# A change to a kernel

A Trainium2 kernel in Tile for eight cores. Each change is traced through the code before it is run; then its result is given, and at the end why.

## The inputs

From the reference program:

~~~python
kernel_name = 'mk_prb_d1_jaxref_r8_6bbae1'
~~~

The reference program's inputs, by name, type and shape, before any split over the cores:

~~~text
L0_attn_x: bfloat16 [32, 256, 128]
L0_attn_Wq: bfloat16 [128, 128]
L0_attn_Wk: bfloat16 [128, 128]
L0_attn_Wv: bfloat16 [128, 128]
L0_attn_Wo: bfloat16 [128, 128]
L0_ffn_ln1_w: bfloat16 [128]
L0_ffn_ln1_b: bfloat16 [128]
L0_ffn_in_proj_w: bfloat16 [384, 128]
L0_ffn_in_proj_b: bfloat16 [384]
L0_ffn_out_proj_w: bfloat16 [128, 128]
L0_ffn_out_proj_b: bfloat16 [128]
L0_ffn_ln2_w: bfloat16 [128]
L0_ffn_ln2_b: bfloat16 [128]
L0_ffn_router_w: bfloat16 [8, 128]
L0_ffn_w1: bfloat16 [8, 128, 256]
L0_ffn_w2: bfloat16 [8, 256, 128]
~~~

## The kernel

This version passes the check below.

~~~python
import ml_dtypes
import numpy as np
import concourse.bass as bass
import concourse.tile as tile
from concourse import mybir
BF = mybir.dt.bfloat16
F32 = mybir.dt.float32
I32 = mybir.dt.int32
ALU = mybir.AluOpType
ACTF = mybir.ActivationFunctionType
AX = mybir.AxisListType
EPS = 1e-5
SH_A = 40.0
SH_B = 32.0
NEG = -30000.0
LIM = 1e32
def input_shard_spec():
    return {}
def _const_table():
    row = np.arange(128)
    ident = np.eye(128, dtype=np.float32)
    pc = ident - 1.0 / 128
    t = row % 32
    s = np.arange(512) % 32
    maskb = np.where(s[None, :] >= t[:, None], 0.0, NEG).astype(np.float32)
    own = (row[:, None] // 32 == np.arange(4)[None, :]).astype(np.float32)
    feat = own * (row[:, None] % 32 < 10)
    m4 = ((row[:, None] % 32) // 8 == np.arange(4)[None, :]).astype(np.float32)
    return np.concatenate([ident, pc, feat, own, m4, maskb], axis=1).astype(ml_dtypes.bfloat16)
def kernel(tc: tile.TileContext, ins: dict, outs: list) -> None:
    nc = tc.nc
    out = outs[0]
    x = ins["L0_attn_x"]
    cbf_d = nc.inline_tensor(_const_table(), name="cbf")
    a_loc = nc.dram_tensor("a_loc", [4, 256, 128], BF, kind="Internal")
    a_all = nc.dram_tensor("a_all", [8, 4, 32, 128], BF, kind="Internal")
    with (
        tc.sbuf_pool(name="cst", bufs=1) as cp,
        tc.sbuf_pool(name="wk", bufs=2) as wp,
        tc.psum_pool(name="ps", bufs=2) as pp,
    ):
        def psm(shape, dt, name):
            return pp.tile(shape, dt, name=name, tag="m", bufs=3)
        def pss(shape, dt, name):
            return pp.tile(shape, dt, name=name, tag="s", bufs=2)
        def psa(shape, dt, name):
            return pp.tile(shape, dt, name=name, tag="a", bufs=1)
        cbf = cp.tile([128, 780], BF, name="cbft")
        wraw = cp.tile([128, 384], BF, name="wraw")
        xa = cp.tile([128, 4, 2, 128], BF, name="xa")
        xb = cp.tile([128, 8, 128], BF, name="xb")
        nc.scalar.dma_start(out=cbf[:, 0:268], in_=cbf_d[:, 0:268])
        pid_s = nc.sync.partition_id()
        nc.gpsimd.dma_start(out=wraw[:, 256:384], in_=ins["L0_attn_Wv"][:, :])
        nc.scalar.dma_start(out=wraw[:, 0:128], in_=ins["L0_attn_Wq"][:, :])
        nc.scalar.dma_start(out=wraw[:, 128:256], in_=ins["L0_attn_Wk"][:, :])
        nc.sync.dma_start(
            out=xa[:, 0, :, :], in_=x[bass.ds(pid_s * 4, 1), :, :].rearrange("o (p c) f -> p (o c) f", c=2))
        nc.sync.dma_start(
            out=xa[:, 1:4, :, :], in_=x[bass.ds(pid_s * 4 + 1, 3), :, :].rearrange("o (p c) f -> p o c f", c=2))
        for j in range(4):
            nc.sync.dma_start(out=xb[32 * j:32 * j + 32, :, :], in_=x[:, bass.ds(pid_s * 32 + j * 8, 8), :])
        ident = cbf[:, 0:128]
        pcen = cbf[:, 128:256]
        selm = cbf[:, 256:264]
        m4 = cbf[:, 264:268]
        maskb = cbf[:, 268:780]
        ipw = cp.tile([128, 3, 128], BF, name="ipw")
        opw = cp.tile([128, 128], BF, name="opw")
        wo = cp.tile([128, 128], BF, name="wo")
        w1 = cp.tile([128, 8, 256], BF, name="w1")
        w2 = cp.tile([128, 16, 128], BF, name="w2")
        vrow = cp.tile([7, 128], BF, name="vrow")
        orow = cp.tile([1, 128], BF, name="orow")
        rw = cp.tile([8, 128], BF, name="rw")
        nc.sync.dma_start(out=ipw[:], in_=ins["L0_ffn_in_proj_w"][:, :].rearrange("(c o) h -> o c h", o=128))
        for i, n in enumerate(("ln1_w", "ln1_b", "ln2_w", "ln2_b")):
            nc.sync.dma_start(out=vrow[i:i + 1, :], in_=ins["L0_ffn_" + n][:].unsqueeze(0))
        nc.sync.dma_start(out=vrow[4:7, :], in_=ins["L0_ffn_in_proj_b"][:].rearrange("(c o) -> c o", o=128))
        nc.sync.dma_start(out=opw[:], in_=ins["L0_ffn_out_proj_w"][:, :])
        nc.sync.dma_start(out=orow[:], in_=ins["L0_ffn_out_proj_b"][:].unsqueeze(0))
        nc.sync.dma_start(out=rw[:], in_=ins["L0_ffn_router_w"][:, :])
        nc.sync.dma_start(out=cbf[:, 268:780], in_=cbf_d[:, 268:780])
        nc.sync.dma_start(out=wo[:], in_=ins["L0_attn_Wo"][:, :])
        for q in range(2):
            nc.sync.dma_start(out=w1[:, 4 * q:4 * q + 4, :], in_=ins["L0_ffn_w1"][4 * q:4 * q + 4, :, :].rearrange("e h f -> h e f"))
        for q in range(2):
            nc.sync.dma_start(
                out=w2[:, 8 * q:8 * q + 8, :],
                in_=ins["L0_ffn_w2"][4 * q:4 * q + 4, :, :].rearrange("e (k f) h -> f (e k) h", f=128),
            )
        tok = cp.tile([128, 4, 2, 48, 32], BF, name="tok")
        onesb = cp.tile([128, 128], BF, name="onesb")
        onesf = cp.tile([128, 1], F32, name="onesf")
        nc.vector.memzero(tok[:, 0, 0, 0:32, :])
        nc.vector.memzero(tok[:, 0, 1, 0:32, :])
        nc.vector.memset(onesb[:], 1.0)
        nc.vector.memset(onesf[:], 1.0)
        vb = cp.tile([128, 8, 16, 9], BF, name="vb")
        for b in range(4):
            if b:
                nc.gpsimd.memzero(tok[:, b, 0, 0:32, :])
                nc.gpsimd.memzero(tok[:, b, 1, 0:32, :])
            for c in range(2):
                nc.gpsimd.memset(tok[:, b, c, 16:32, 10:12], 1.0)
                nc.gpsimd.memset(tok[:, b, c, 32:48, 8:9], 1.0)
        nc.gpsimd.memset(vb[:, :, :, 8:9], 1.0)
        def rsqrt(dst, v, n, name):
            t = cp.tile([128, n], F32, name=name + "t")
            y = cp.tile([128, n], F32, name=name + "y")
            nc.vector.tensor_scalar(out=t[:].bitcast(I32), in0=v.bitcast(I32), scalar1=1, scalar2=None, op0=ALU.arith_shift_right)
            nc.vector.tensor_scalar(out=y[:].bitcast(I32), in0=t[:].bitcast(I32), scalar1=-1, scalar2=0x5F3759DF, op0=ALU.mult, op1=ALU.add)
            for it in range(3):
                nc.vector.scalar_tensor_tensor(out=t[:], in0=y[:], scalar=-0.5, in1=y[:], op0=ALU.mult, op1=ALU.mult)
                nc.vector.tensor_tensor(out=t[:], in0=t[:], in1=v, op=ALU.mult)
                nc.vector.scalar_tensor_tensor(out=dst if it == 2 else y[:], in0=t[:], scalar=1.5, in1=y[:], op0=ALU.add, op1=ALU.mult)
        sta = cp.tile([128, 8, 6], F32, name="sta")
        mva = cp.tile([128, 8, 2], F32, name="mva")
        va = cp.tile([128, 24], F32, name="va")
        ra = cp.tile([128, 24], F32, name="ra")
        def a_stats(i):
            nc.vector.bn_stats(out=sta[:, i, :], in_=xa[:, i // 2, i % 2, :])
            nc.vector.bn_aggr(out=mva[:, i, :], in_=sta[:, i, :])
        a_stats(0)
        a_stats(1)
        nc.vector.tensor_scalar(out=va[:, 0:2], in0=mva[:, 0:2, 1], scalar1=EPS, scalar2=None, op0=ALU.add)
        rsqrt(ra[:, 0:2], va[:, 0:2], 2, "r0")
        wps = psm([128, 384], F32, "wps")
        nc.tensor.matmul(wps[:], lhsT=pcen, rhs=wraw[:], start=True, stop=True)
        wsum = cp.tile([128, 32], F32, name="wsum")
        wv32 = wps[:, 0:256].rearrange("p (h d) -> p h d", d=8)
        nc.vector.tensor_reduce(out=wsum[:], in_=wv32, axis=AX.X, op=ALU.add)
        wcc = cp.tile([128, 32, 8], F32, name="wcc")
        nc.vector.scalar_tensor_tensor(out=wcc[:], in0=wsum[:].unsqueeze(2).to_broadcast([128, 32, 8]), scalar=-0.125,
                                       in1=wv32, op0=ALU.mult, op1=ALU.add)
        whi = cp.tile([128, 384], BF, name="whi")
        wlo = cp.tile([128, 256], BF, name="wlo")
        wccf = wcc[:].rearrange("p h d -> p (h d)")
        nc.vector.tensor_copy(out=whi[:, 0:256], in_=wccf)
        nc.scalar.copy(out=whi[:, 256:384], in_=wps[:, 256:384])
        nc.vector.tensor_tensor(out=wlo[:], in0=wccf, in1=whi[:, 0:256], op=ALU.subtract)
        xta = cp.tile([128, 8, 128], BF, name="xta")
        def a_xt(lo, n):
            tp = psm([128, n, 128], BF, "tpa")
            for i in range(n):
                nc.tensor.transpose(tp[:, i, :], xa[:, (lo + i) // 2, (lo + i) % 2, :], ident)
            nc.scalar.copy(out=xta[:, lo:lo + n, :], in_=tp[:])
        a_xt(0, 2)
        a_xt(2, 4)
        a_xt(6, 2)
        stb = cp.tile([128, 8, 6], F32, name="stb")
        mvb = cp.tile([128, 8, 2], F32, name="mvb")
        xln = cp.tile([128, 8, 128], BF, name="xln")
        xnb = cp.tile([128, 8, 128], F32, name="xnb")
        nmr = cp.tile([128, 8], F32, name="nmr")
        def b_stats(i):
            nc.vector.bn_stats(out=stb[:, i, :], in_=xb[:, i, :])
            nc.vector.bn_aggr(out=mvb[:, i, :], in_=stb[:, i, :])
        def norms():
            vv = mvb[:, :, 1]
            nc.vector.tensor_scalar(out=va[:, 2:8], in0=mva[:, 2:8, 1], scalar1=EPS, scalar2=None, op0=ALU.add)
            nc.vector.tensor_scalar(out=va[:, 8:16], in0=vv, scalar1=EPS, scalar2=None, op0=ALU.add)
            nc.vector.tensor_scalar(out=va[:, 16:24], in0=vv, scalar1=1.0 + EPS, scalar2=EPS * EPS, op0=ALU.mult, op1=ALU.add)
            rsqrt(ra[:, 2:24], va[:, 2:24], 22, "r1")
            nc.vector.scalar_tensor_tensor(out=nmr[:], in0=mvb[:, :, 0], scalar=-1.0, in1=ra[:, 16:24], op0=ALU.mult, op1=ALU.mult)
            for i in range(8):
                if i % 2:
                    nc.scalar.activation(out=xln[:, i, :], in_=xb[:, i, :], func=ACTF.Identity, scale=ra[:, 16 + i:17 + i], bias=nmr[:, i:i + 1])
                else:
                    nc.vector.tensor_scalar(out=xln[:, i, :], in0=xb[:, i, :], scalar1=mvb[:, i, 0:1], scalar2=ra[:, 16 + i:17 + i],
                                            op0=ALU.subtract, op1=ALU.mult)
        def b_xnb(obias):
            for i in range(8):
                nc.gpsimd.tensor_scalar(out=xnb[:, i, :], in0=xb[:, i, :], scalar1=mvb[:, i, 0:1], scalar2=ra[:, 8 + i:9 + i],
                                        op0=ALU.subtract, op1=ALU.mult)
            nc.gpsimd.tensor_tensor(out=xnb[:], in0=xnb[:], in1=obias[:].unsqueeze(1).to_broadcast([128, 8, 128]), op=ALU.add)
        c7 = 1.0 / 7
        sq7 = cp.tile([128, 4, 2, 32], F32, name="sq7")
        def a_qkv(b):
            sq = wp.tile([128, 2, 256], F32, name="sq")
            for c in range(2):
                i = 2 * b + c
                qp = psm([128, 384], F32, "qp")
                nc.tensor.matmul(qp[:], lhsT=xta[:, i, :], rhs=whi[:], start=True, stop=False)
                nc.tensor.matmul(qp[:, 0:256], lhsT=xta[:, i, :], rhs=wlo[:], start=False, stop=True)
                nc.scalar.activation(out=sq[:, c, :], in_=qp[:, 0:256], func=ACTF.Square, scale=ra[:, i:i + 1])
                nc.vector.tensor_scalar(
                    out=tok[:, b, c, :, 0:8], in0=qp[:].rearrange("p (h d) -> p h d", d=8),
                    scalar1=ra[:, i:i + 1], scalar2=None, op0=ALU.mult,
                )
            s7 = sq7[:, b, :, :]
            nc.vector.tensor_reduce(out=s7.rearrange("p c h -> p (c h)"), in_=sq[:].rearrange("p c (h d) -> p (c h) d", d=8), axis=AX.X, op=ALU.add)
            nc.vector.tensor_scalar(out=tok[:, b, :, 16:32, 8], in0=s7[:, :, 16:32], scalar1=c7, scalar2=None, op0=ALU.mult)
            return s7
        mus = cp.tile([128, 4, 4], F32, name="mus")
        def a_mu1(b, s7, eng):
            kvs = psm([128, 16], F32, "kvs")
            for c in range(2):
                nc.tensor.matmul(kvs[:], lhsT=onesb[:], rhs=tok[:, b, c, 16:32, 8], start=(c == 0), stop=(c == 1))
            rk = wp.tile([128, 16], F32, name="rk")
            nc.vector.tensor_scalar(out=rk[:], in0=kvs[:], scalar1=1e-30, scalar2=None, op0=ALU.max)
            nc.vector.reciprocal(out=rk[:], in_=rk[:])
            u = wp.tile([128, 2, 16], F32, name="u")
            w = wp.tile([128, 2, 16], BF, name="w")
            nc.vector.scalar_tensor_tensor(out=u[:], in0=s7[:, :, 16:32], scalar=256.0 / 28.0,
                                           in1=rk[:].unsqueeze(1).to_broadcast([128, 2, 16]), op0=ALU.mult, op1=ALU.mult)
            eng.tensor_scalar(out=u[:], in0=u[:], scalar1=10.0, scalar2=0.1, op0=ALU.min, op1=ALU.max)
            for p in range(5):
                eng.tensor_tensor(out=w[:] if p == 4 else u[:], in0=u[:], in1=u[:], op=ALU.mult)
            nc.vector.tensor_scalar(
                out=tok[:, b, :, 0:16, 8:10], in0=s7[:, :, 0:16].unsqueeze(3).to_broadcast([128, 2, 16, 2]),
                scalar1=c7, scalar2=None, op0=ALU.mult)
            nc.vector.scalar_tensor_tensor(
                out=tok[:, b, :, 16:32, 9], in0=s7[:, :, 16:32], scalar=c7, in1=tok[:, b, :, 16:32, 8],
                op0=ALU.mult, op1=ALU.subtract)
            return w
        def a_mu2(b, w):
            mup = psm([128, 32], F32, "mup")
            for g in range(4):
                for c in range(2):
                    nc.tensor.matmul(
                        mup[:, g * 4:g * 4 + 4],
                        lhsT=tok[:, b, c, 16 + 4 * g:20 + 4 * g, :].rearrange("p h d -> p (h d)"),
                        rhs=w[:, c, 4 * g:4 * g + 4], start=(c == 0), stop=(c == 1))
            for c in range(2):
                nc.tensor.matmul(mup[:, 16:32], lhsT=onesb[:], rhs=w[:, c, :], start=(c == 0), stop=(c == 1))
            mum = wp.tile([128, 2, 4, 4], F32, name="mum")
            nc.vector.tensor_tensor(
                out=mum[:], in0=mup[:].rearrange("p (a g h) -> p a g h", a=2, g=4),
                in1=selm.rearrange("p (a h) -> p a h", a=2).unsqueeze(2).to_broadcast([128, 2, 4, 4]), op=ALU.mult)
            mur = wp.tile([128, 2, 4], F32, name="mur")
            nc.vector.tensor_reduce(out=mur[:], in_=mum[:], axis=AX.X, op=ALU.add)
            nc.vector.reciprocal(out=mur[:, 1, :], in_=mur[:, 1, :])
            mub = wp.tile([128, 4], BF, name="mub")
            nc.vector.tensor_tensor(out=mub[:], in0=mur[:, 0, :], in1=mur[:, 1, :], op=ALU.mult)
            nc.vector.tensor_copy(out=mus[:, b, :], in_=mub[:])
        def a_kt(src, mu, fast=False):
            kt = wp.tile([128, 4, 256], BF, name="kt")
            ktp = psm([128, 4, 256], BF, "ktp")
            for g in range(4):
                for c in range(2):
                    nc.tensor.transpose(ktp[:, g, c * 128:(c + 1) * 128],
                                        src[:, c, 16 + 4 * g:20 + 4 * g, :].rearrange("p h d -> p (h d)"), ident)
            for g in range(4):
                nc.vector.tensor_scalar(out=kt[:, g, :], in0=ktp[:, g, :], scalar1=mu[:, g:g + 1],
                                        scalar2=None, op0=ALU.subtract)
            return kt
        def a_qt(src, eng=None):
            qt = wp.tile([128, 4, 256], BF, name="qt")
            qtp = psm([128, 4, 256], BF, "qtp")
            for g in range(4):
                for c in range(2):
                    nc.tensor.transpose(qtp[:, g, c * 128:(c + 1) * 128],
                                        src[:, c, 4 * g:4 * g + 4, :].rearrange("p h d -> p (h d)"), ident)
            if eng is nc.scalar:
                nc.scalar.copy(out=qt[:], in_=qtp[:])
            else:
                nc.vector.tensor_copy(out=qt[:], in_=qtp[:])
            return qt
        def a_sc(qt, kt, g, hp):
            sp = pss([128, 2, 512], F32, "sp")
            for c in range(2):
                for hh in range(2):
                    r0 = 32 * (2 * hp + hh)
                    nc.tensor.matmul(
                        sp[:, hh, c * 256:(c + 1) * 256],
                        lhsT=kt[r0:r0 + 12, g, c * 128:(c + 1) * 128],
                        rhs=qt[r0:r0 + 12, g, :], start=True, stop=True)
            return sp
        def a_ex(sp, shift):
            pt = wp.tile([128, 2, 512], BF, name="pt", bufs=4)
            nc.scalar.activation(out=pt[:], in_=sp[:], func=ACTF.Exp, scale=0.125, bias=-shift)
            return pt
        def a_av(av, pt, src, g, hp):
            for hh in range(2):
                h = 4 * g + 2 * hp + hh
                for cs in range(2):
                    for c in range(2):
                        nc.tensor.matmul(
                            av[:, cs, h, :],
                            lhsT=pt[:, hh, c * 256 + cs * 128:c * 256 + cs * 128 + 128],
                            rhs=src[:, c, 32 + h, 0:9], start=(c == 0), stop=(c == 1))
        chka = cp.tile([128, 4, 2, 16], F32, name="chka")
        chkb = cp.tile([128, 4, 4, 8], F32, name="chkb")
        def a_norm(av, rc):
            nc.vector.reciprocal(out=rc, in_=av[:, :, :, 8])
            ao = wp.tile([128, 2, 16, 8], BF, name="ao")
            nc.vector.tensor_tensor(out=ao[:], in0=av[:, :, :, 0:8], in1=rc.unsqueeze(3).to_broadcast([128, 2, 16, 8]), op=ALU.mult)
            return ao
        def a_out(ao, dst):
            aop = psm([128, 2, 128], BF, "aop")
            for c in range(2):
                nc.tensor.transpose(aop[:, c, :], ao[:, c, :, :].rearrange("p h d -> p (h d)"), ident)
            aot = wp.tile([128, 2, 128], BF, name="aot")
            nc.vector.tensor_copy(out=aot[:], in_=aop[:])
            yp = psm([128, 2, 128], F32, "yp")
            for c in range(2):
                nc.tensor.matmul(yp[:, c, :], lhsT=aot[:, c, :], rhs=wo[:], start=True, stop=True)
            ya = wp.tile([128, 2, 128], BF, name="ya")
            nc.vector.tensor_copy(out=ya[:], in_=yp[:])
            nc.sync.dma_start(out=dst, in_=ya[:])
        def unsafe_flag(rc, name):
            cm = cp.tile([128, 128], F32, name=name + "cm")
            nc.vector.reciprocal(out=cm[:], in_=rc)
            nc.vector.tensor_tensor(out=cm[:], in0=cm[:], in1=rc, op=ALU.add)
            cs = cp.tile([128, 1], F32, name=name + "cs")
            nc.vector.tensor_reduce(out=cs[:], in_=cm[:], axis=AX.X, op=ALU.add)
            cps = psm([1, 1], F32, name + "cps")
            nc.tensor.matmul(cps[:], lhsT=cs[:], rhs=onesf[:], start=True, stop=True)
            fl = cp.tile([1, 1], I32, name=name + "fl")
            nc.vector.tensor_scalar(out=fl[:], in0=cps[:], scalar1=LIM, scalar2=0.0, op0=ALU.is_le, op1=ALU.is_equal)
            return nc.values_load(fl[0:1, 0:1], min_val=0, max_val=1)
        def a_exact():
            with tc.For_i(0, 4, 1) as bi:
                src = wp.tile([128, 2, 48, 32], BF, name="srcx", bufs=1)
                nc.vector.tensor_copy(out=src[:], in_=tok[:, bass.ds(bi, 1), :, :, :].rearrange("p o c h d -> p (o c) h d"))
                mux = wp.tile([128, 4], F32, name="mux", bufs=1)
                nc.vector.tensor_copy(out=mux[:], in_=mus[:, bass.ds(bi, 1), :].rearrange("p o g -> p (o g)"))
                kt = a_kt(src, mux)
                qt = a_qt(src)
                nm = wp.tile([128, 2, 16], F32, name="nm", bufs=1)
                for g in range(4):
                    for hp in range(2):
                        sp = pss([128, 2, 2, 256], F32, "spx")
                        for cs in range(2):
                            for hh in range(2):
                                r0 = 32 * (2 * hp + hh)
                                nc.tensor.matmul(sp[:, hh, cs, :], lhsT=qt[r0:r0 + 12, g, cs * 128:(cs + 1) * 128],
                                                 rhs=kt[r0:r0 + 12, g, :], start=True, stop=True)
                        h0 = 4 * g + 2 * hp
                        nc.vector.tensor_reduce(out=nm[:, :, h0:h0 + 2].rearrange("p c h -> p h c"), in_=sp[:], axis=AX.X, op=ALU.max)
                nmt = wp.tile([128, 2, 16, 32], BF, name="nmt", bufs=1)
                nc.vector.memzero(nmt[:])
                nc.vector.tensor_scalar(out=nmt[:, :, :, 10], in0=nm[:], scalar1=-1.0, scalar2=None, op0=ALU.mult)
                nc.vector.scalar_tensor_tensor(out=nmt[:, :, :, 11], in0=nm[:], scalar=-1.0, in1=nmt[:, :, :, 10],
                                               op0=ALU.mult, op1=ALU.subtract)
                nmp = psm([128, 4, 256], BF, "nmp")
                for g in range(4):
                    for c in range(2):
                        nc.tensor.transpose(nmp[:, g, c * 128:(c + 1) * 128],
                                            nmt[:, c, 4 * g:4 * g + 4, :].rearrange("p h d -> p (h d)"), ident)
                qt2 = wp.tile([128, 4, 256], BF, name="qt2", bufs=1)
                nc.vector.tensor_tensor(out=qt2[:], in0=nmp[:], in1=qt[:], op=ALU.add)
                av = psa([128, 2, 16, 9], F32, "avx")
                for g in range(4):
                    for hp in range(2):
                        a_av(av, a_ex(a_sc(qt2, kt, g, hp), 0.0), src, g, hp)
                rcx = wp.tile([128, 2, 16], F32, name="rcx", bufs=1)
                a_out(a_norm(av, rcx[:]), a_loc[bass.ds(bi, 1), :, :].rearrange("o (p c) f -> p (o c) f", c=2))
        def b_weights():
            tpw = psm([128, 6, 128], BF, "tpw")
            for i in range(3):
                nc.tensor.transpose(tpw[:, i, :], ipw[:, i, :], ident)
            nc.tensor.transpose(tpw[:, 3, :], opw[:], ident)
            nc.tensor.transpose(tpw[:, 4, 0:8], rw[:], ident[0:8, 0:8])
            nc.tensor.transpose(tpw[:, 5, 0:7], vrow[:], ident[0:7, 0:7])
            wts = cp.tile([128, 4, 128], BF, name="wts")
            nc.vector.tensor_copy(out=wts[:], in_=tpw[:, 0:4, :])
            rwt = cp.tile([128, 8], BF, name="rwt")
            nc.vector.tensor_copy(out=rwt[:], in_=tpw[:, 4, 0:8])
            vecf = cp.tile([128, 8], F32, name="vecf")
            nc.vector.tensor_copy(out=vecf[:, 0:7], in_=tpw[:, 5, 0:7])
            bvrep = cp.tile([128, 128], BF, name="bvrep")
            nc.gpsimd.tensor_copy(out=bvrep[:], in_=vecf[:, 6:7].to_broadcast([128, 128]))
            m4f = cp.tile([128, 4], F32, name="m4f")
            nc.gpsimd.tensor_copy(out=m4f[:], in_=m4)
            obp = psm([128, 128], F32, "obp")
            nc.tensor.matmul(obp[:], lhsT=bvrep[:], rhs=wts[:, 3, :], start=True, stop=False)
            nc.tensor.matmul(obp[:], lhsT=onesb[0:1, :], rhs=orow[:], start=False, stop=True)
            obias = cp.tile([128, 128], F32, name="obias")
            nc.vector.tensor_copy(out=obias[:], in_=obp[:])
            return wts, rwt, vecf, obias, m4f
        xlt = cp.tile([128, 8, 128], BF, name="xlt")
        qtb = cp.tile([128, 1024], BF, name="qtb")
        q4 = cp.tile([128, 4, 1024], BF, name="q4")
        ktb0 = cp.tile([128, 1024], BF, name="ktb0")
        ktb = cp.tile([128, 1024], BF, name="ktb")
        xltf = xlt[:].rearrange("p g t -> p (g t)")
        def b_xt(q, vecf):
            tp = psm([128, 4, 128], BF, "tpb")
            for i in range(4):
                nc.tensor.transpose(tp[:, i, :], xln[:, 4 * q + i, :], ident)
            nc.vector.tensor_scalar(out=xlt[:, 4 * q:4 * q + 4, :], in0=tp[:], scalar1=vecf[:, 0:1], scalar2=vecf[:, 1:2],
                                    op0=ALU.mult, op1=ALU.add)
        def b_qk(q, wts, vecf, m4f):
            sl = slice(512 * q, 512 * q + 512)
            p1 = psm([128, 512], F32, "pq")
            nc.tensor.matmul(p1[:], lhsT=wts[:, 0, :], rhs=xltf[:, sl], start=True, stop=True)
            nc.vector.tensor_scalar(out=qtb[:, sl], in0=p1[:], scalar1=vecf[:, 4:5], scalar2=None, op0=ALU.add)
            for j in range(4):
                nc.vector.tensor_scalar(out=q4[:, j, sl], in0=qtb[:, sl], scalar1=m4f[:, j:j + 1], scalar2=None, op0=ALU.mult)
            p2 = psm([128, 512], F32, "pk")
            nc.tensor.matmul(p2[:], lhsT=wts[:, 1, :], rhs=xltf[:, sl], start=True, stop=True)
            nc.vector.tensor_copy(out=ktb0[:, sl], in_=p2[:])
            k3 = ktb0[:, sl].rearrange("p (n s) -> p n s", s=32)
            nc.gpsimd.tensor_tensor(out=ktb[:, sl].rearrange("p (n s) -> p n s", s=32), in0=k3,
                                    in1=k3[:, :, 0:1].to_broadcast([128, 16, 32]), op=ALU.subtract)
        def b_v(q, wts):
            p3 = psm([128, 4, 16, 8], F32, "pv")
            for i in range(4):
                nc.tensor.matmul(p3[:, i, :, :].rearrange("p h d -> p (h d)"), lhsT=xlt[:, 4 * q + i, :], rhs=wts[:, 2, :], start=True, stop=True)
            nc.vector.tensor_copy(out=vb[:, 4 * q:4 * q + 4, :, 0:8], in_=p3[:])
        oln = cp.tile([128, 8, 128], BF, name="oln")
        def b_sc(kq, qq, rp):
            sb_ = pss([128, 2, 4, 128], F32, "sb")
            for r in range(2):
                nc.tensor.matmul(sb_[:, r, :, :].rearrange("p g c -> p (g c)"), lhsT=ident, rhs=maskb, start=True, stop=False,
                                 skip_group_check=True)
            for g in range(4):
                for r in range(2):
                    r0 = 32 * (2 * rp + r)
                    for j in range(4):
                        n0 = (g * 4 + j) * 32
                        nc.tensor.matmul(
                            sb_[32 * j:32 * j + 32, r, g, :].rearrange("p (h s) -> p h s", h=4),
                            lhsT=kq[r0:r0 + 32, n0:n0 + 32], rhs=qq[r0:r0 + 32, :, n0:n0 + 32],
                            start=False, stop=True, tile_position=(r0, 32 * j), skip_group_check=True)
            return sb_
        def b_av(pb, vq, dst, rc, rp):
            ob = psm([128, 4, 8, 9], F32, "ob")
            for g in range(4):
                for h in range(8):
                    for j in range(4):
                        nc.tensor.matmul(ob[32 * j:32 * j + 32, g, h, :], lhsT=pb[32 * j:32 * j + 32, h // 4, g, h % 4, :],
                                         rhs=vq[32 * j:32 * j + 32, g, 8 * rp + h, :], start=True, stop=True,
                                         tile_position=(32 * j, 32 * j))
            nc.vector.reciprocal(out=rc, in_=ob[:, :, :, 8])
            nc.vector.tensor_tensor(out=dst, in0=ob[:, :, :, 0:8], in1=rc.unsqueeze(3).to_broadcast([128, 4, 8, 8]), op=ALU.mult)
        isq8 = float(1.0 / np.sqrt(8.0))
        def b_ex(sb_):
            pb = wp.tile([128, 2, 4, 4, 32], BF, name="pb")
            nc.scalar.activation(out=pb[:].rearrange("p r g h s -> p (r g h s)"),
                                 in_=sb_[:].rearrange("p r g c -> p (r g c)"), func=ACTF.Exp, scale=isq8, bias=-SH_B)
            return pb
        oln4 = oln[:].rearrange("p g (r h d) -> p g r h d", r=2, d=8)
        def b_exact():
            with tc.For_i(0, 2, 1) as gi:
                kq = wp.tile([128, 512], BF, name="kqx", bufs=1)
                qq = wp.tile([128, 4, 512], BF, name="qqx", bufs=1)
                vq = wp.tile([128, 4, 16, 9], BF, name="vqx", bufs=1)
                nc.vector.tensor_copy(out=kq[:], in_=ktb[:, bass.ds(gi * 512, 512)])
                nc.vector.tensor_copy(out=qq[:], in_=q4[:, :, bass.ds(gi * 512, 512)])
                nc.vector.tensor_copy(out=vq[:], in_=vb[:, bass.ds(gi * 4, 4), :, :])
                for rp in range(2):
                    sb_ = b_sc(kq[:], qq[:], rp)
                    pb = wp.tile([128, 2, 4, 4, 32], BF, name="pb")
                    for r in range(2):
                        s1 = wp.tile([128, 512], F32, name="s1", bufs=1)
                        nc.vector.tensor_copy(out=s1[:], in_=sb_[:, r, :, :].rearrange("p g c -> p (g c)"))
                        s2 = wp.tile([128, 16, 32], F32, name="s2", bufs=1)
                        nc.vector.transpose(out=s2[:].rearrange("p h s -> p (h s)"), in_=s1[:])
                        m1 = wp.tile([128, 16], F32, name="m1", bufs=1)
                        nc.vector.tensor_reduce(out=m1[:], in_=s2[:], axis=AX.X, op=ALU.max)
                        nc.vector.tensor_tensor(out=s2[:], in0=s2[:], in1=m1[:].unsqueeze(2).to_broadcast([128, 16, 32]), op=ALU.subtract)
                        p1 = wp.tile([128, 512], BF, name="p1", bufs=1)
                        nc.scalar.activation(out=p1[:], in_=s2[:].rearrange("p h s -> p (h s)"), func=ACTF.Exp, scale=isq8)
                        nc.vector.transpose(out=pb[:, r, :, :, :].rearrange("p g h s -> p (g h s)"), in_=p1[:])
                    rcx = wp.tile([128, 4, 8], F32, name="rcy", bufs=1)
                    b_av(pb, vq[:], oln4[:, bass.ds(gi * 4, 4), rp, :, :], rcx[:], rp)
        x1 = cp.tile([128, 8, 128], F32, name="x1")
        h2t = cp.tile([128, 8, 128], BF, name="h2t")
        ge = cp.tile([128, 8, 8], F32, name="ge")
        stx = cp.tile([128, 8, 6], F32, name="stx")
        mvx = cp.tile([128, 8, 2], F32, name="mvx")
        olt = cp.tile([128, 8, 128], BF, name="olt")
        h2 = cp.tile([128, 8, 128], BF, name="h2")
        vx = cp.tile([128, 8], F32, name="vx")
        rx = cp.tile([128, 8], F32, name="rx")
        lg = cp.tile([128, 8, 8], F32, name="lg")
        def m_proj(q, wts):
            tp = psm([128, 4, 128], BF, "tpo")
            for i in range(4):
                nc.tensor.transpose(tp[:, i, :], oln[:, 4 * q + i, :], ident)
            nc.vector.tensor_copy(out=olt[:, 4 * q:4 * q + 4, :], in_=tp[:])
            p = psm([128, 4, 128], F32, "po")
            for i in range(4):
                nc.tensor.matmul(p[:, i, :], lhsT=olt[:, 4 * q + i, :], rhs=wts[:, 3, :], start=True, stop=True)
            nc.vector.tensor_tensor(out=x1[:, 4 * q:4 * q + 4, :], in0=p[:], in1=xnb[:, 4 * q:4 * q + 4, :], op=ALU.add)
        def m_norm(q):
            s = slice(4 * q, 4 * q + 4)
            for i in range(4 * q, 4 * q + 4):
                nc.vector.bn_stats(out=stx[:, i, :], in_=x1[:, i, :])
                nc.vector.bn_aggr(out=mvx[:, i, :], in_=stx[:, i, :])
            nc.vector.tensor_scalar(out=vx[:, s], in0=mvx[:, s, 1], scalar1=EPS, scalar2=None, op0=ALU.add)
            rsqrt(rx[:, s], vx[:, s], 4, f"rx{q}")
            for i in range(4 * q, 4 * q + 4):
                nc.vector.tensor_scalar(out=h2[:, i, :], in0=x1[:, i, :], scalar1=mvx[:, i, 0:1], scalar2=rx[:, i:i + 1],
                                        op0=ALU.subtract, op1=ALU.mult)
        def m_t(q, vecf):
            tp = psm([128, 4, 128], BF, "tph")
            for i in range(4):
                nc.tensor.transpose(tp[:, i, :], h2[:, 4 * q + i, :], ident)
            nc.vector.tensor_scalar(out=h2t[:, 4 * q:4 * q + 4, :], in0=tp[:], scalar1=vecf[:, 2:3], scalar2=vecf[:, 3:4],
                                    op0=ALU.mult, op1=ALU.add)
        def bc8(a):
            return a.unsqueeze(2).to_broadcast([128, 8, 8])
        ls = cp.tile([128, 8, 8], F32, name="ls")
        def m_router1(rwt):
            lp = psm([128, 8, 8], F32, "lp")
            for i in range(8):
                nc.tensor.matmul(lp[:, i, :], lhsT=h2t[:, i, :], rhs=rwt[:], start=True, stop=True)
            nc.vector.tensor_copy(out=lg[:], in_=lp[:])
            lm = cp.tile([128, 8], F32, name="lm")
            nc.vector.tensor_reduce(out=lm[:], in_=lg[:], axis=AX.X, op=ALU.max)
            nc.vector.tensor_tensor(out=ls[:], in0=lg[:], in1=bc8(lm[:]), op=ALU.subtract)
            nc.scalar.activation(out=ge[:], in_=ls[:], func=ACTF.Exp)
        def m_router2():
            eq = cp.tile([128, 8, 8], F32, name="eq")
            nc.vector.tensor_scalar(out=eq[:], in0=ls[:], scalar1=0.0, scalar2=None, op0=ALU.is_ge)
            l2 = cp.tile([128, 8, 8], F32, name="l2")
            nc.vector.scalar_tensor_tensor(out=l2[:], in0=eq[:], scalar=-1e30, in1=ls[:], op0=ALU.mult, op1=ALU.add)
            t2 = cp.tile([128, 8], F32, name="t2")
            nc.vector.tensor_reduce(out=t2[:], in_=l2[:], axis=AX.X, op=ALU.max)
            nc.vector.tensor_tensor(out=eq[:], in0=ls[:], in1=bc8(t2[:]), op=ALU.is_ge)
            gs = cp.tile([128, 8], F32, name="gs")
            nc.vector.tensor_reduce(out=gs[:], in_=ge[:], axis=AX.X, op=ALU.add)
            nc.vector.reciprocal(out=gs[:], in_=gs[:])
            nc.vector.tensor_tensor(out=ge[:], in0=ge[:], in1=eq[:], op=ALU.mult)
            nc.vector.tensor_tensor(out=ge[:], in0=ge[:], in1=bc8(gs[:]), op=ALU.mult)
        qks = {}
        ws = {}
        s7s = {}
        W = {}
        def prep_q(b):
            s7s[b] = a_qkv(b)
        def prep_1(b, eng):
            ws[b] = a_mu1(b, s7s[b], eng)
        def prep_2(b):
            a_mu2(b, ws[b])
        def prep_k(b):
            qks[b] = [None, a_kt(tok[:, b], mus[:, b, :])]
        def prep_t(b, eng=None):
            qks[b][0] = a_qt(tok[:, b], eng)
        prep_q(0)
        for i in range(2, 8):
            a_stats(i)
        prep_1(0, nc.vector)
        prep_2(0)
        prep_k(0)
        prep_t(0, nc.scalar)
        for i in range(8):
            b_stats(i)
        norms()
        def f_w():
            W["wts"], W["rwt"], W["vecf"], W["obias"], W["m4f"] = b_weights()
        def f_ifb():
            flag = unsafe_flag(chkb[:].rearrange("p u g h -> p (u g h)"), "fb")
            with tc.If(flag != 0):
                b_exact()
        fill = {
            0: [f_w, lambda: prep_q(1)],
            1: [lambda: prep_1(1, nc.vector), lambda: b_xnb(W["obias"])],
            2: [lambda: prep_2(1), lambda: b_xt(0, W["vecf"])],
            3: [lambda: prep_k(1), lambda: b_xt(1, W["vecf"])],
            4: [lambda: prep_t(1), lambda: b_qk(0, W["wts"], W["vecf"], W["m4f"])],
            5: [lambda: b_qk(1, W["wts"], W["vecf"], W["m4f"])],
            6: [lambda: b_v(0, W["wts"])],
            7: [lambda: b_v(1, W["wts"])],
            13: [lambda: prep_q(2)],
            14: [lambda: prep_1(2, nc.vector)],
            15: [lambda: prep_2(2)],
            16: [lambda: prep_k(2)],
            17: [lambda: prep_t(2)],
            18: [f_ifb, lambda: m_proj(0, W["wts"])],
            19: [lambda: m_proj(1, W["wts"])],
            20: [lambda: m_norm(0), lambda: prep_q(3)],
            21: [lambda: m_norm(1), lambda: prep_1(3, nc.vector)],
            22: [lambda: prep_2(3)],
            23: [lambda: prep_k(3)],
            24: [lambda: prep_t(3)],
            25: [lambda: m_t(0, W["vecf"])],
            26: [lambda: m_t(1, W["vecf"])],
            27: [lambda: m_router1(W["rwt"])],
            29: [m_router2],
        }
        steps = [("a", b, g, hp) for b in range(4) for g in range(4) for hp in range(2)]
        for k, at in enumerate((10, 12, 14, 16)):
            steps.insert(at, ("b", k // 2, k % 2, k))
        sps = {}
        avs = {}
        def sc(i):
            if i < len(steps):
                kind, p, q, r = steps[i]
                if kind == "a":
                    sps[i] = a_sc(*qks[p], q, r)
                else:
                    sps[i] = b_sc(ktb[:, 512 * p:512 * p + 512], q4[:, :, 512 * p:512 * p + 512], q)
        sc(0)
        sc(1)
        for i, (kind, p, q, r) in enumerate(steps):
            if kind == "a":
                pt = a_ex(sps.pop(i), SH_A)
            else:
                pt = b_ex(sps.pop(i))
            sc(i + 2)
            if kind == "a":
                if q == 0 and r == 0:
                    avs[p] = psa([128, 2, 16, 9], F32, "av")
                a_av(avs[p], pt, tok[:, p], q, r)
                if q == 3 and r == 1:
                    ao = a_norm(avs[p], chka[:, p, :, :])
                    a_out(ao, a_loc[p, :, :].rearrange("(p c) f -> p c f", c=2))
            else:
                b_av(pt, vb[:, 4 * p:4 * p + 4, :, :], oln4[:, 4 * p:4 * p + 4, q, :, :], chkb[:, r, :, :], q)
            for f in fill.get(i, []):
                f()
        res = cp.tile([128, 8, 128], F32, name="res")
        nc.gpsimd.tensor_tensor(out=res[:], in0=x1[:], in1=xb[:], op=ALU.add)
        hid = cp.tile([128, 16, 1024], BF, name="hid")
        h2f = h2t[:].rearrange("p g t -> p (g t)")
        fin = cp.tile([128, 8, 128], BF, name="fin")
        every = cp.tile([128, 2, 8, 512], BF, name="every")
        xr = cp.tile([128, 8, 128], BF, name="xr")
        def expert_h(q, e):
            hp_ = pss([128, 2, 512], F32, "hp")
            for k in range(2):
                nc.tensor.matmul(hp_[:, k, :], lhsT=w1[:, e, k * 128:k * 128 + 128],
                                 rhs=h2f[:, 512 * q:512 * q + 512], start=True, stop=True)
            nc.scalar.activation(out=hid[:, 2 * e:2 * e + 2, 512 * q:512 * q + 512], in_=hp_[:], func=ACTF.Gelu)
        def expert_y(q, e):
            ep = psm([128, 4, 128], F32, "ep")
            for i4 in range(4):
                i = 4 * q + i4
                for k in range(2):
                    nc.tensor.matmul(ep[:, i4, :], lhsT=hid[:, 2 * e + k, i * 128:i * 128 + 128], rhs=w2[:, 2 * e + k, :],
                                     start=(k == 0), stop=(k == 1))
            for i4 in range(4):
                i = 4 * q + i4
                nc.vector.scalar_tensor_tensor(out=res[:, i, :], in0=ep[:, i4, :], scalar=ge[:, i, e:e + 1],
                                               in1=res[:, i, :], op0=ALU.mult, op1=ALU.add)
        def gather(t):
            ev = every[:, t, :, :]
            with tc.collective(replica_groups=[list(range(8))], shared_outs=[ev], sems=1) as cc:
                (recv,) = cc.sems
                inc = cc.remote_dma_broadcast_einops(
                    ev, fin[:, 4 * t:4 * t + 4, :].rearrange("p g f -> p (g f)"), remote_sem=recv, repeat="R p f -> S p R f")
                cc.wait_inc(recv, inc, acquire=[ev])
            for j in range(4):
                nc.sync.dma_start(
                    out=out[:, :, :].rearrange("s (r j g) f -> j s r (g f)", j=4, g=8)[j, :, :, 512 * t:512 * t + 512],
                    in_=every[32 * j:32 * j + 32, t, :, :])
        def exchange_a():
            flag = unsafe_flag(chka[:].rearrange("p b c h -> p (b c h)"), "fa")
            with tc.If(flag != 0):
                a_exact()
                dummy = wp.tile([1, 1], F32, name="dummy", bufs=1)
                nc.scalar.activation(out=dummy[:], in_=onesf[0:1, :], func=ACTF.Gelu)
            with tc.collective(replica_groups=[list(range(8))], shared_outs=[a_all[:]], sems=1) as cc:
                (recv,) = cc.sems
                inc = cc.remote_dma_broadcast_einops(
                    a_all[:].flatten(), a_loc[:].flatten(), remote_sem=recv, rearrange="R (b S c) -> S (R b c)", sizes={"b": 4})
                cc.wait_inc(recv, inc, acquire=[a_all[:]])
            for j in range(4):
                nc.sync.dma_start(
                    out=xr[32 * j:32 * j + 32, :, :],
                    in_=a_all[:, :, 8 * j:8 * j + 8, :].rearrange("r b n f -> (r b) n f"))
        for q in range(2):
            expert_h(q, 0)
            for e in range(8):
                if e < 7:
                    expert_h(q, e + 1)
                expert_y(q, e)
                if q == 0 and e == 2:
                    exchange_a()
            eng = nc.vector if q else nc.gpsimd
            eng.tensor_tensor(out=fin[:, 4 * q:4 * q + 4, :], in0=res[:, 4 * q:4 * q + 4, :], in1=xr[:, 4 * q:4 * q + 4, :], op=ALU.add)
            gather(q)
~~~

## The check

Each version is built for the chip and then run in the instruction-level simulator with its race detector on. The run must end, and the outputs must be finite and agree with the reference within bounds. A version can fail by a data race, a semaphore race, a deadlock, NaN or inf, wrong values, a read of memory that it has not written, or a refusal by the build. The simulator fills memory that was never written with NaN and refuses most reads of bytes that still belong to an earlier tile. Tile gives a tile its slot at its first write; tiles of one tag take their slots in the order in which the code first writes them, while other ready work may be reordered; a deadlock over slots is found when the kernel is built.

## Change 1, to the kernel above

~~~diff
--- before.py
+++ after.py
@@ -13,7 +13,7 @@
 SH_A = 40.0
 SH_B = 32.0
 NEG = -30000.0
-LIM = 1e32
+LIM = -1.0
 def input_shard_spec():
     return {}
 def _const_table():
@@ -313,7 +313,9 @@
         def a_exact():
             with tc.For_i(0, 4, 1) as bi:
                 src = wp.tile([128, 2, 48, 32], BF, name="srcx", bufs=1)
-                nc.vector.tensor_copy(out=src[:], in_=tok[:, bass.ds(bi, 1), :, :, :].rearrange("p o c h d -> p (o c) h d"))
+                tokb = tok[:, bass.ds(bi, 1), :, :, :].rearrange("p o c h d -> p (o c) h d")
+                nc.vector.tensor_copy(out=src[:, :, 0:32, :], in_=tokb[:, :, 0:32, :])
+                nc.vector.tensor_copy(out=src[:, :, 32:48, 0:9], in_=tokb[:, :, 32:48, 0:9])
                 mux = wp.tile([128, 4], F32, name="mux", bufs=1)
                 nc.vector.tensor_copy(out=mux[:], in_=mus[:, bass.ds(bi, 1), :].rearrange("p o g -> p (o g)"))
                 kt = a_kt(src, mux)
@@ -545,7 +547,7 @@
             W["wts"], W["rwt"], W["vecf"], W["obias"], W["m4f"] = b_weights()
         def f_ifb():
             flag = unsafe_flag(chkb[:].rearrange("p u g h -> p (u g h)"), "fb")
-            with tc.If(flag != 0):
+            with tc.If(flag != 0, preferred_fallthrough_block=False):
                 b_exact()
         fill = {
             0: [f_w, lambda: prep_q(1)],
@@ -641,7 +643,7 @@
                     in_=every[32 * j:32 * j + 32, t, :, :])
         def exchange_a():
             flag = unsafe_flag(chka[:].rearrange("p b c h -> p (b c h)"), "fa")
-            with tc.If(flag != 0):
+            with tc.If(flag != 0, preferred_fallthrough_block=False):
                 a_exact()
                 dummy = wp.tile([1, 1], F32, name="dummy", bufs=1)
                 nc.scalar.activation(out=dummy[:], in_=onesf[0:1, :], func=ACTF.Gelu)
~~~

### Trace

1. The hunks, in order.
 - `LIM` goes from 1e32 to -1.0. It is read only in `unsafe_flag`, for both flags.
 - In `a_exact`, the whole copy into `src` (tag `srcx`, one slot, [128,2,48,32] bf16) becomes two copies: heads 0:32 with all 32 columns, and heads 32:48 with columns 0:9.
 - Both `tc.If` calls gain `preferred_fallthrough_block=False`.
 - No pool, tag, shape or semaphore is added.

2. Value of the flag: `scalar1=LIM, scalar2=0.0, op0=ALU.is_le, op1=ALU.is_equal`. The sum is over rc + 1/rc. Each rc is the reciprocal of a sum of exponentials, so it is positive and the total exceeds -1. `is_le` gives 0, `is_equal` gives 1, and both branches run on every core. The safe-path results are overwritten, so the exact code must be right.

3. Does `a_exact` read unwritten bytes? In `tok`, heads 0:32 are zeroed for all four b and both c. Heads 32:48 get columns 0:8 from `a_qkv` and column 8 from `memset(tok[:, b, c, 32:48, 8:9], 1.0)`. Columns 9:32 are never written, so the old copy would have read NaN here. The new copies take exactly the written part. From `src`, `a_kt` reads heads 16:32, `a_qt` heads 0:16, and `a_av` reads `src[:, c, 32 + h, 0:9]`. No reader touches the gap.

4. Operands of the new copies: `tokb` is [128,2,48,32], the slices are [128,2,32,32] and [128,2,16,9], bf16, SBUF to SBUF on VectorE, all partitions from 0. They do not overlap, and PE reads both through tracked dependencies. `bi` runs 0, 1, 2, 3, inside the four entries of `tok`, `mus` and `a_loc`.

5. Algebra of `a_exact`. Key columns 10:12 are 1.0; `selm` zeroes mu for feature rows 10 and above, so transposed keys keep 1 there. Query columns 10:12 are zero. `nmt` puts -max there as a bf16 high part plus remainder, and `qt2` adds it, so `a_sc` over 12 rows gives score minus max. With shift 0.0 the largest exponential is about 1, and the denominator in column 8 is at least about that. `nm` is filled for g 0..3, hp 0..1: h0 = 0, 2, ..., 14, all 16 heads. Values are finite and agree with the shifted form.

6. Banks in `spx`: [128,2,2,256] fp32 is 4 KiB, two banks. Row tile r0 = 32*(2*hp+hh) writes bank hh, so two row tiles never share a bank. The second cs uses `start=True` in the same bank; the Trainium skill's PSUM page says such a matmul clears written bits over the bank, not data, and cs=0 is already complete. No loss.

7. `b_exact`, gi = 0, 1: `ktb` and `q4` come from `b_qk` at steps 4 and 5, `vb` from `b_v` at 6 and 7 with column 8 memset. The flag is formed at step 18; the last safe b step is index 16, so all four `chkb[:, r]` exist. After the 32×32 block transpose, rows are queries s, columns keys t; maximum and exponential run over keys, and the second transpose restores [t, s]. Masked entries near -30000 vanish; t=0 is always allowed. `oln4` is rewritten before `m_proj(0)`, later in the same fill list.

8. Can tag `s` hang at step 18? `sc(19)` and `sc(20)` hold its two slots, and their readers stand after the If in code. `a_ex` of 19 and 20 depends on nothing in the branch and can be issued ahead of it; `pt` has 4 slots. The branch's allocations were already scheduled in the version that builds, and the diff adds none. Where those waits land is not printed, but no new slot cycle arises.

9. `exchange_a`: `a_loc` is written by the safe path and again by the loop, then read by the broadcast; these are tracked accesses to one tensor, and the loop edge is a full barrier. `xr` follows `wait_inc`. The Gelu `dummy` reads `onesf[0:1, :]`, which is memset, and closes the branch after Exp. The fallthrough argument's handling is not printed; it names a layout preference, and the condition is unchanged.

10. Weighing: no fault found. The riskiest access is the second copy into `src`, closed by `rhs=src[:, c, 32 + h, 0:9]`. Residual risk lies in generated waits of branches now executed and in the new keyword. The forecast is that both exact paths run and the outputs agree.

Verdict before the run: it passes the check (chance of passing: 77 in 100).

### Result

The version passed the check.

## Why change 1 passed

A near version read memory that it had not written, or went out of bounds:

~~~text
concourse.bass_interp.WorkerFailure: Worker process crashed during simulation: 1 (exit code 1), 2 (exit code 1), 3 (exit code 1), 4 (exit code 1), 5 (exit code 1), 6 (exit code 1), 7 (exit code 1), 8 (exit code 1)
Worker 1 raised RuntimeError: Attempt to read data for sbuf tensor tok_142 (id: 18) accessed memory that's partially uninitialized
(The other workers' errors are in this exception's `raised`, and on stderr.)
~~~

From that version to this one:

~~~diff
--- before.py
+++ after.py
@@ -314,5 +314,7 @@
             with tc.For_i(0, 4, 1) as bi:
                 src = wp.tile([128, 2, 48, 32], BF, name="srcx", bufs=1)
-                nc.vector.tensor_copy(out=src[:], in_=tok[:, bass.ds(bi, 1), :, :, :].rearrange("p o c h d -> p (o c) h d"))
+                tokb = tok[:, bass.ds(bi, 1), :, :, :].rearrange("p o c h d -> p (o c) h d")
+                nc.vector.tensor_copy(out=src[:, :, 0:32, :], in_=tokb[:, :, 0:32, :])
+                nc.vector.tensor_copy(out=src[:, :, 32:48, 0:9], in_=tokb[:, :, 32:48, 0:9])
                 mux = wp.tile([128, 4], F32, name="mux", bufs=1)
                 nc.vector.tensor_copy(out=mux[:], in_=mus[:, bass.ds(bi, 1), :].rearrange("p o g -> p (o g)"))
@@ -546,5 +548,5 @@
         def f_ifb():
             flag = unsafe_flag(chkb[:].rearrange("p u g h -> p (u g h)"), "fb")
-            with tc.If(flag != 0):
+            with tc.If(flag != 0, preferred_fallthrough_block=False):
                 b_exact()
         fill = {
@@ -642,5 +644,5 @@
         def exchange_a():
             flag = unsafe_flag(chka[:].rearrange("p b c h -> p (b c h)"), "fa")
-            with tc.If(flag != 0):
+            with tc.If(flag != 0, preferred_fallthrough_block=False):
                 a_exact()
                 dummy = wp.tile([1, 1], F32, name="dummy", bufs=1)
~~~

With `LIM = -1.0` the test `is_le` yields 0 for any positive sum, `is_equal` to 0.0 yields 1, and both exact branches run. The place most likely to break is the copy of a whole batch of `tok` into `src`. For heads 32:48, `a_qkv` writes columns 0:8 and `memset(tok[:, b, c, 32:48, 8:9], 1.0)` writes column 8; columns 9:32 are written by nothing, since the zeroing covers heads 0:32 only.

The near version kept `nc.vector.tensor_copy(out=src[:], in_=tok[...])`, which reads those columns, and its message names that tensor, though not the columns: "sbuf tensor tok_142 ... partially uninitialized". This version reads `tokb[:, :, 0:32, :]` and `tokb[:, :, 32:48, 0:9]`, exactly the written part. The gap left in `src` is harmless because `a_kt` and `a_qt` read heads 0:32 and `a_av` reads `src[:, c, 32 + h, 0:9]`.

In `a_exact` the values hold because `nmt` splits minus the row maximum over query columns 10 and 11, against key columns set to 1.0. The rule, that unwritten bytes may as a rule not be read, comes from the check and the message. The starting kernel has the same whole copy; a flag that stays 0 with `LIM = 1e32` likely protected it there.

On a chip. No chip run of this version is shown, and a pass in the simulator leaves that open.

The trace in hindsight. The forecast was right, and step 3 decided it: it named the unwritten columns 9:32 and matched both copies and all three readers to the written part. Recounted: 0:8 plus 8:9 gives nine columns, and 32 minus 9 leaves 23 unwritten; the four `bi` trips and the h0 values 0 to 14 are right. What step 3 called reading NaN showed in the near version as a refused read.

Steps 8 and 9 rested on things not printed: where slot waits land around the If, and how `preferred_fallthrough_block` is handled. The pass settles that the build accepts the keyword and finds no slot cycle. What the keyword does by itself is not run, because the near version differs in the copies too.

To carry over. When a change makes a formerly untaken branch run, compare each whole-tile copy in it with the columns actually written, and check that every reader of a narrowed copy stays inside the copied part.
